# A change to a kernel

A Trainium2 kernel in raw Bass. Each change is traced through the code before it is run; then its result is given, and at the end why.

## The inputs

From the reference program:

~~~python
kernel_name = 'mk_recurrent_d2_jaxref_r8_718d5f'
~~~

The reference program's inputs, by name, type and shape:

~~~text
L0_attn_hidden_states: float32 [1, 1024, 256]
L0_attn_Wq: float32 [256, 2048]
L0_attn_bq: float32 [2048]
L0_attn_Wc: float32 [256, 1]
L0_attn_bc: float32 [1]
L0_attn_Wk: float32 [256, 128]
L0_attn_bk: float32 [128]
L0_attn_Wv: float32 [256, 128]
L0_attn_bv: float32 [128]
L0_attn_Wlk: float32 [256, 2048]
L0_attn_blk: float32 [2048]
L0_attn_Wlv: float32 [256, 2048]
L0_attn_blv: float32 [2048]
L0_attn_qn_w: float32 [128]
L0_attn_kn_w: float32 [128]
L0_attn_sink_k: float32 [16, 128]
L0_attn_sink_v: float32 [16, 128]
L0_attn_Wo: float32 [2048, 256]
L0_attn_bo: float32 [256]
L0_ffn_router_w: float32 [32, 256]
L0_ffn_gate_w: float32 [32, 96, 256]
L0_ffn_up_w: float32 [32, 96, 256]
L0_ffn_down_w: float32 [32, 256, 96]
L1_attn_Wq: float32 [2048, 256]
L1_attn_bq: float32 [2048]
L1_attn_Wk: float32 [512, 256]
L1_attn_bk: float32 [512]
L1_attn_Wv: float32 [512, 256]
L1_attn_bv: float32 [512]
L1_attn_Wo: float32 [256, 2048]
L1_attn_bo: float32 [256]
L1_attn_key_weights: float32 [32]
L1_ffn_weight: float32 [256, 256]
L1_ffn_lora_A: float32 [8, 16, 256]
L1_ffn_lora_B: float32 [8, 256, 16]
L1_ffn_router_w: float32 [8, 256]
~~~

## The kernel

This version passes the check below. Parts that the changes do not touch are left out, as marked.

~~~python
import numpy as np
import concourse.bass as bass
from concourse import mybir
from contextlib import ExitStack
F32 = mybir.dt.float32
BF16 = mybir.dt.bfloat16
FR = mybir.dt.float32r
I32 = mybir.dt.int32
U16 = mybir.dt.uint16
ALU = mybir.AluOpType
ACT = mybir.ActivationFunctionType
AX = mybir.AxisListType.X
P = 128
S = 1024
T = S // P
# ... lines 16 to 27 left out
G1, HPG, HD1 = 8, 4, 64
# ... lines 29 to 32 left out
def ge(eng, sem, value):
    if not isinstance(value, int) or value > 0:
        eng.wait_ge(sem, value)
class Link:
    def __init__(self, eng, sem, base=0):
        self.eng, self.sem, self.count, self.base = eng, sem, 0, base
# ... lines 39 to 57 left out
def build(nc, din, dout):
    with ExitStack() as ctx:
# ... lines 60 to 62 left out
        def sem(name):
            return ctx.enter_context(nc.semaphore(name))
# ... lines 65 to 105 left out
        PS = ctx.enter_context(nc.psum_tensor("PS", [P, 8, 512], F32))
# ... lines 107 to 111 left out
        def load(sp, dst, src):
            sp.dma_start(dst, src).then_inc(consts, 16)
            loads["n"] = loads.get("n", 0) + 1
        def layer_norm(tag, XN, with_loads):
# ... lines 116 to 120 left out
            with nc.Block() as block:
# ... lines 122 to 149 left out
                def _(dve):
# ... lines 151 to 161 left out
                    for t in range(T):
                        nc.vector.tensor_scalar(XN[:, t, :], X[:, t, :], MV[:, t, 0:1], SC[:, 1, t:t + 1],
                                                ALU.subtract, ALU.mult).then_inc(xn_ready, 1)
# ... lines 165 to 174 left out
                def _(act):
                    for t in range(T):
                        act.wait_ge(turned, t + 1)
                        nc.scalar.activation(XNT[:, :, t * P:(t + 1) * P],
                                             PS[:, t % 4, 0:D].rearrange("p (k n) -> p k n", k=KT),
                                             ACT.Copy).then_inc(copied, 1)
        def route(tag, LG, e0, E, K, compress):
# ... lines 182 to 208 left out
            with nc.Block() as block:
# ... lines 210 to 242 left out
                def _(act):
                    if compress:
                        act.wait_ge(c_max, 1)
                        nc.scalar.activation(MROW[0:1, 0:S], MROW[0:1, 0:S], ACT.Exp).then_inc(c_exp, 1)
# ... lines 247 to 249 left out
                    nc.scalar.activation(WT[0:E, :].rearrange("e (j n) -> e j n", j=2), PS[0:E, 1:3, :],
                                         ACT.Copy).then_inc(w_copied, 1)
# ... lines 252 to 265 left out
                def _(dve):
                    v = nc.vector
                    if compress:
# ... lines 269 to 272 left out
                        row = MROW[0:1, 0:S].rearrange("p (c r) -> p c r", r=RB)
# ... lines 274 to 277 left out
                        v.tensor_tensor(row, row, small.unsqueeze(2).to_broadcast([1, C0, RB]),
                                        ALU.subtract).then_inc(c_max, 1)
# ... lines 280 to 290 left out
                    v.tensor_tensor(buf(6), buf(0), each(T8[:, :, 0]), ALU.subtract).then_inc(shifted, 1)
# ... lines 292 to 294 left out
                    src, dst, step = 3, 4, 1
                    while step < E:
# ... lines 297 to 299 left out
                        src, dst, step = dst, src, 2 * step
# ... lines 301 to 342 left out
        MROW = BIG[:, 0:S + P + C0]
# ... lines 344 to 374 left out
        with nc.Block() as block:
            @block.sync
            def _(sp):
                def step(g, p):
                    ge(sp, h_used, UN * (g - 1))
                    sp.dma_start(WG[:, p], din["gate_t"][:, bass.ds(g * QKV, QKV)]
                                 .rearrange("(k p) n -> p k n", p=P)).then_inc(w_loaded[p], 16)
                    sp.dma_start(WU[:, p], din["up_t"][:, bass.ds(g * QKV, QKV)]
                                 .rearrange("(k p) n -> p k n", p=P)).then_inc(w_loaded[p], 16)
                    sp.dma_start(WD[:, p], din["down_t"][bass.ds(g * QKV, QKV), :]
                                 .rearrange("(c p) n -> p c n", p=P)).then_inc(w_loaded[p], 16)
                    for c, a, b, e in pieces:
                        sp.dma_start(WX[a:b, p, c, :],
                                     wt_dram[bass.ds(g * EG + e, 1), :].to_broadcast([b - a, S])
                                     ).then_inc(w_loaded[p], 16)
# ... lines 390 to 395 left out
            def _(pe):
                def down(v, p, c, n, first):
                    pe.wait_ge(h_ready, v + 1)
                    for j in range(4):
                        t = 4 * n + j
                        ins = nc.tensor.matmul(PS[:, t // 2, (t % 2) * D:(t % 2 + 1) * D],
                                               HU[:, n, j * P:(j + 1) * P], WD[:, p, c, :],
                                               start=(first and t % 2 == 0), stop=False, skip_group_check=True)
                    ins.then_inc(h_used, 1)
                def step(g, p):
                    pe.wait_ge(w_loaded[p], (g - p) * (8 * MOE_LOADS) + 16 * MOE_LOADS)
                    for c in range(CH):
                        for n in range(2):
                            v = g * UN + (2 * c + n)
                            s = (2 * c + n) % 2
                            for bank, w, used, done in ((4, WG, g_used, g_done), (5, WU, h_ready, u_done)):
                                ge(pe, used, v - 1)
                                for k in range(KT):
                                    ins = nc.tensor.matmul(PS[:, bank + 2 * s, :], w[:, p, k, c * P:(c + 1) * P],
                                                           XNT[:, k, n * 512:(n + 1) * 512],
                                                           start=(k == 0), stop=(k == KT - 1))
                                ins.then_inc(done, 1)
                            if c or n:
                                q = 2 * c + n - 1
                                down(v - 1, p, q // 2, q % 2, isinstance(g, int) and g == 0 and q < 2)
                            elif not (isinstance(g, int) and g == 0):
                                down(v - 1, 1 - p, CH - 1, 1, False)
# ... lines 423 to 429 left out
            def _(act):
                def step(g):
                    for q in range(UN):
                        v = g * UN + q
                        act.wait_ge(g_done, v + 1)
                        ge(act, h_ready, v - 1)
                        nc.scalar.activation(SG[:, q % 2, :], PS[:, 4 + 2 * (q % 2), :], ACT.Silu).then_inc(g_used, 1)
# ... lines 437 to 444 left out
            def _(dve):
                def step(g, p):
                    dve.wait_ge(w_loaded[p], (g - p) * (8 * MOE_LOADS) + 16 * MOE_LOADS)
                    for q in range(UN):
                        v = g * UN + q
                        c, n = q // 2, q % 2
                        dve.wait_ge(g_used, v + 1)
                        nc.vector.tensor_tensor(SG[:, q % 2, :], SG[:, q % 2, :],
                                                WX[:, p, c, n * 512:(n + 1) * 512], ALU.mult).then_inc(hu_link, 1)
                        dve.wait_ge(hu_link, v + 1)
                        dve.wait_ge(u_done, v + 1)
                        ge(dve, h_used, v - 1)
                        nc.vector.tensor_tensor(HU[:, q % 2, :], SG[:, q % 2, :], PS[:, 5 + 2 * (q % 2), :],
                                                ALU.mult).then_inc(h_ready, 1)
# ... lines 459 to 477 left out
        B_PJ, B_QK, B_S, B_PT, B_CTX = 0, 2, 3, 5, 6
# ... lines 479 to 481 left out
        with nc.Block() as block:
# ... lines 483 to 489 left out
            def _(dve):
# ... lines 491 to 496 left out
                for a in range(2):
                    v.tensor_tensor(C0T[:, :, a * HD0:(a + 1) * HD0], tcos,
                                    wn[:, a:a + 1, :].to_broadcast([P, T, HD0]), ALU.mult)
                    for b in range(2):
                        v.tensor_tensor(S0T[:, :, a * ROPE0 + 32 * b:a * ROPE0 + 32 * b + 32],
                                        tsin[:, :, 32 * b:32 * b + 32],
                                        wn[:, a:a + 1, 32 * (1 - b):32 * (1 - b) + 32].to_broadcast([P, T, 32]),
# ... lines 504 to 506 left out
        def real(h, n):
            return not isinstance(h, int) or 0 <= h < n
        with nc.Block() as block:
            @block.sync
            def _(sp):
                def step(h, p):
                    ge(sp, biased, T * (h - 1))
                    sp.dma_start(WR[:, p], din["w0"][:, bass.ds(h * QKV, QKV)]
                                 .rearrange("(k p) n -> p k n", p=P)).then_inc(wq_loaded[p], 16)
                    sp.dma_start(BR[:, p, :], din["b0"][bass.ds(h, 1), :].to_broadcast([P, QKV])
                                 ).then_inc(wq_loaded[p], 16)
# ... lines 518 to 523 left out
            def _(pe):
                def project(h, p, t):
                    if t == 0:
                        pe.wait_ge(wq_loaded[p], (h - p) * 16 + 32)
                    ge(pe, biased, T * h + t - 1)
                    for k in range(KT):
                        ins = nc.tensor.matmul(PS[:, B_PJ + t % 2, 0:QKV], XNT[:, k, t * P:(t + 1) * P],
                                               WR[:, p, k, :], start=(k == 0), stop=(k == KT - 1))
                    ins.then_inc(projected, 1)
                def turn(h, t):
                    pe.wait_ge(roped, 2 * h + (t // 4 + 1))
                    ge(pe, qkt_ready, T * h + t)
# ... lines 536 to 538 left out
                def scores(h, p, t):
                    b = B_S + t % 2
                    pe.wait_ge(qkt_ready, T * h + t + 1)
                    ge(pe, expd, T * h + t - 1)
# ... lines 543 to 550 left out
                def turn_p(h, t):
                    pe.wait_ge(p_ready, T * h + t + 1)
                    ge(pe, pt_ready, T * h + t)
# ... lines 554 to 557 left out
                def values(h, p, t):
# ... lines 559 to 561 left out
                    if t % 4 == 0:
                        ge(pe, ctx_copied, 2 * h + t // 4 - 1)
# ... lines 564 to 569 left out
                def step(i, p):
                    for t in range(T):
                        if real(i, H0):
                            project(i, p, t)
                        h, u = lagged(i, t, LAG_TURN)
                        if real(h, H0):
                            turn(h, u)
                        h, u = lagged(i, t, LAG_SCORES)
                        if real(h, H0):
                            scores(h, 1 - p if t >= LAG_SCORES else p, u)
                        h, u = lagged(i, t, LAG_TURN_P)
                        if real(h, H0):
                            turn_p(h, u)
                        h, u = lagged(i, t, LAG_VALUES)
                        if real(h, H0):
                            values(h, 1 - p if t >= LAG_VALUES else p, u)
# ... lines 586 to 593 left out
            def _(dve):
                v = nc.vector
                def bias(h, p, t):
                    if t == 0:
                        dve.wait_ge(wq_loaded[p], (h - p) * 16 + 32)
                    ge(dve, ctx_done, T * (h - 2) + min(t + 2, T))
                    dve.wait_ge(projected, T * h + t + 1)
                    v.tensor_tensor(RAW[:, p, t, :], PS[:, B_PJ + t % 2, 0:QKV], BR[:, p, :],
# ... lines 602 to 613 left out
                def rope(h, p, f):
                    n = 2 * h + f
                    dve.wait_ge(swapped, n + 1)
                    ge(dve, turned, T * (h - 1) + 4 * f + 4)
                    tt = slice(4 * f, 4 * f + 4)
# ... lines 619 to 630 left out
                def normalise(h, t):
                    s, u = t % 2, T * h + t
                    dve.wait_ge(expd, u + 1)
                    v.reciprocal(RS[:, s, :], LS[:, s, :]).then_inc(recip_link, 1)
# ... lines 635 to 641 left out
                def step(i, p):
                    for t in range(T):
                        h, u = lagged(i, t, LAG_SCORES + 1)
                        if real(h, H0):
                            normalise(h, u)
                        if real(i, H0):
                            bias(i, p, t)
                        if t == 0 and real(i - 1, H0):
                            rope(i - 1, 1 - p, 0)
                        if t == 4 and real(i - 1, H0):
                            rope(i - 1, 1 - p, 1)
                        h, u = lagged(i, t, LAG_SCORES)
                        if real(h, H0):
                            maxima(h, u)
                        h, u = lagged(i, t, LAG_VALUES + 1)
                        if u % 4 == 3 and real(h, H0):
                            copy_ctx(h, u // 4)
                        if t == 4 and real(i, H0):
                            square_sums(i, p, 0)
                        if t == 0 and real(i - 1, H0):
                            square_sums(i - 1, 1 - p, 1)
# ... lines 663 to 670 left out
            def _(act):
                def square(h, p, f):
                    n = 2 * h + f
                    act.wait_ge(biased, T * h + 4 * f + 4)
                    ge(act, roped, n)
                    tt = slice(4 * f, 4 * f + 4)
# ... lines 677 to 680 left out
                def copy_qk(h, t):
                    act.wait_ge(turned, T * h + t + 1)
                    nc.scalar.activation(QKT[:, :, t * P:(t + 1) * P],
                                         PS[:, B_QK, 0:256].rearrange("p (a n) -> p a n", a=2),
                                         ACT.Copy).then_inc(qkt_ready, 1)
                def exps(h, t):
                    s, u = t % 2, T * h + t
                    act.wait_ge(maxed, u + 1)
                    ge(act, p_turned, u - 1)
# ... lines 690 to 693 left out
                def copy_pt(h, t):
                    s, u = t % 2, T * h + t
                    act.wait_ge(p_turned, u + 1)
                    ge(act, ctx_done, u - 1)
                    lo = 0 if t else P
                    nc.scalar.activation(PT0[:, s, lo:2 * P], PS[:, B_PT, lo:2 * P], ACT.Copy)
                    nc.scalar.activation(PT0[0:C0 + 1, s, 2 * P:3 * P], PS[0:C0 + 1, B_PT, 2 * P:3 * P],
                                         ACT.Copy).then_inc(pt_ready, 1)
                def step(i, p):
                    for t in range(T):
                        h, u = lagged(i, t, LAG_TURN)
                        if real(h, H0):
                            copy_qk(h, u)
                        h, u = lagged(i, t, LAG_SCORES)
                        if real(h, H0):
                            exps(h, u)
                        h, u = lagged(i, t, LAG_TURN_P)
                        if real(h, H0):
                            copy_pt(h, u)
                        if t == 3 and real(i, H0):
                            square(i, p, 0)
                        if t == 7 and real(i, H0):
                            square(i, p, 1)
# ... lines 717 to 724 left out
            def _(pool):
                g = nc.gpsimd
                def scale(h, p, f):
                    n = 2 * h + f
                    link = Link(pool, nrm_link, n * (RSQRT_TENSOR_STEPS + 1))
                    tt = slice(4 * f, 4 * f + 4)
                    pool.wait_ge(summed, n + 1)
                    r = NRM[:, 2, f, :]
                    rsqrt_tensor_steps(g, link, r, NRM[:, 0, f, :], NRM[:, 1, f, :], NRM[:, 3, f, :], NC)
                    x = RAW[:, p, tt, 0:256].rearrange("p t (a d) -> p a t d", a=2)
                    for a in range(2):
                        ins = g.tensor_tensor(x[:, a], x[:, a], r.rearrange("p (a t) -> p a t", a=2)[:, a, :]
                                              .unsqueeze(2).to_broadcast([P, 4, HD0]), ALU.mult)
                    link(ins)
                    sw = TMP[:].rearrange("p a n -> p (a n)")[:, 0:512].rearrange("p (t a d) -> p t a d", t=4, a=2)
                    for a in range(2):
                        for b in range(2):
                            ins = g.tensor_tensor(sw[:, :, a, 32 * b:32 * b + 32],
                                                  x[:, a, :, 32 * (1 - b):32 * (1 - b) + 32],
                                                  S0T[:, tt, a * ROPE0 + 32 * b:a * ROPE0 + 32 * b + 32], ALU.mult)
                    ins.then_inc(swapped, 1)
                def sinks(h, p):
                    ge(pool, scored, T * (h - 1))
                    g.tensor_copy(CK[:, p, C0:C0 + 1], SKT[:, bass.ds(h, 1)]).then_inc(sink_k_set, 1)
                    pool.wait_ge(sink_k_set, h + 1)
                    ge(pool, ctx_done, T * (h - 1))
                    g.tensor_copy(CV[C0:C0 + 1, p, :], SVR[C0:C0 + 1, bass.ds(h * HD0, HD0)]).then_inc(sink_v_set, 1)
                    pool.wait_ge(sink_v_set, h + 1)
                def step(i, p):
                    if real(i - 1, H0):
                        scale(i - 1, 1 - p, 1)
                    if real(i, H0):
                        sinks(i, p)
                        scale(i, p, 0)
# ... lines 759 to 764 left out
        def output(tag, OT, WO, store):
# ... lines 766 to 768 left out
            with nc.Block() as block:
# ... lines 770 to 777 left out
                def _(pe):
                    for t in range(T):
                        ge(pe, used_o, t - 1)
# ... lines 781 to 806 left out
        W16 = BIG[:, 0:S].rearrange("p (j n) -> p j n", j=2)
        AXW = BIG[:, S:2 * S].rearrange("p (j n) -> p j n", j=2)
        with nc.Block() as block:
            @block.tensor
            def _(pe):
# ... lines 812 to 820 left out
                for t in range(T):
                    ge(pe, f_silu, t - 3)
# ... lines 823 to 828 left out
            def _(act):
                act.wait_ge(f_wide, 1)
                nc.scalar.activation(W16, PS[:, 0:2, :], ACT.Copy).then_inc(f_w, 1)
# ... lines 832 to 835 left out
            def _(dve):
                dve.wait_ge(f_w, 1)
                dve.wait_ge(f_ax, 1)
                for j in range(2):
                    nc.vector.scalar_tensor_tensor(out=AXW[:, j, :], in0=PS[:, 2 + j, :], scalar=SCALING1,
# ... lines 841 to 850 stand in the diff
        BR1 = sb1("BR1", [P, 2, QKV])
        KW = sb1("KW", [P, 2, HPG])
        KC = sb1("KC", [P, HPG])
        T1 = sb1("T1", [P, T, 2 * HD1])
        C1T, S1T = T1[:, :, 0:HD1], T1[:, :, HD1:2 * HD1]
        WO1A = sb1("WO1A", [P, NPAIR // 2, D])
        WO1B = XNT[:].rearrange("p k s -> p (k s)").rearrange("p (h n) -> p h n", n=D)
# ... lines 858 to 868 stand in the diff
        q_turned, q_upper, q_split = sem("q1_turned"), sem("q1_upper"), sem("q1_split")
# ... lines 870 to 876 stand in the diff
        NT = 4
        B_PJ, B_O, B_M, B_ST, B_T = 0, 1, 2, 4, 7
        PIECES = []
        for half in range(2):
            for j in range(NT * (half + 1)):
                first = max(half * 512, j * P)
                PIECES.append((half, j, first, (half + 1) * 512 - first,
                               PIECES[-1][4] + PIECES[-1][3] if PIECES else 0))
        NC1 = len(PIECES)
        M_PIECES = [(t, 0, (t + 1) * P, True) for t in range(NT)]
        for t in range(NT, T):
            M_PIECES += [(t, 512, (t - NT + 1) * P, True), (t, 0, 512, False)]
# ... lines 889 to 895 stand in the diff
        SLOT_Q = (10, 11)
        HEADS_Q, HEADS_M, HEADS_MT = 3, 2, 1
# ... lines 898 to 903 stand in the diff
            @block.sync
            def _(sp):
                sp.dma_start(C1T, din["cos1"].rearrange("(t p) d -> p t d", p=P)).then_inc(t1_loaded, 16)
                sp.dma_start(S1T, din["sin1"].rearrange("(t p) d -> p t d", p=P)).then_inc(t1_loaded, 16)
                def load_weights(g, p):
                    if not isinstance(g, int) or g >= 2:
                        sp.wait_ge(biased, T * (g - 1))
                    sp.dma_start(WR1[:, p], din["w1"][:, bass.ds(g * QKV, QKV)]
                                 .rearrange("(k p) n -> p k n", p=P)).then_inc(w1_loaded[p], 16)
                    sp.dma_start(BR1[:, p, :], din["b1"][bass.ds(g, 1), :].to_broadcast([P, QKV])
                                 ).then_inc(w1_loaded[p], 16)
                    sp.dma_start(KW[:, p, :], din["kw"][bass.ds(g, 1), :].to_broadcast([P, HPG])
                                 ).then_inc(w1_loaded[p], 16)
                def step(i, p):
                    for hh in range(HPG):
                        n = HPG * i + hh
                        if hh == 0 and real(i + 1, G1):
                            load_weights(i + 1, 1 - p)
# ... lines 922 to 929 stand in the diff
                sp.dma_start(WO1A[:], wo1[:, 0:NPAIR // 2, :]).then_inc(wo1_loaded, 16)
                with sp.Fori(1, G1 - 2, 2) as i:
                    step(i, 1)
                    step(i + 1, 0)
# ... lines 934 to 939 stand in the diff
                def scores(n, hh, p, c):
                    half, j, first, w, _at = PIECES[c]
                    bank = PS[:, B_ST + c % 3, 0:w]
                    if c == 0:
# ... lines 944 to 955 stand in the diff
                def maxima(n, hh, p, g, c):
                    t, first, w, last = M_PIECES[c]
                    if c == 0:
                        pe.wait_ge(q_split, 2 * n + 1)
                        if hh == 0:
                            pe.wait_ge(k_split, 2 * g + 2)
                    if c == NT:
                        pe.wait_ge(q_split, 2 * n + 2)
                    ge(pe, m_reduced, NC1 * n + c - 1)
                    bank = PS[:, B_M + c % 2, 0:w]
                    ins = nc.tensor.matmul(bank, QH[0:HD1, hh, t * P:(t + 1) * P],
                                           KH[0:HD1, p, first:first + w], start=True, stop=not last)
                    if last:
                        ins = nc.tensor.matmul(bank[:, w - P:w], IDB[:], MASK1[:], start=False, stop=True)
                    ins.then_inc(m_scored, 1)
                def turn_maxima(n, s):
                    pe.wait_ge(m_ready, n + 1)
                    ge(pe, q_split, at_most(2 * (n + HEADS_Q - HEADS_MT - 1) + 1, 2 * NHEAD))
                    nc.tensor.transpose(PS[0:T, B_T, 0:P], MN[:, s, :], ID[:]).then_inc(m_turned, 1)
                def values(n, p, c):
# ... lines 976 to 984 stand in the diff
                def project(g, p, t):
                    if t == 0:
                        pe.wait_ge(w1_scaled, g + 1)
                        ge(pe, q_split, 2 * (HPG * (g - 1) + PJ_HH + HEADS_Q))
                    ge(pe, biased, T * g + t)
                    for k in range(KT):
                        ins = nc.tensor.matmul(PS[:, B_PJ, 0:QKV], XNT[:, k, t * P:(t + 1) * P],
                                               WR1[:, p, k, :], start=(k == 0), stop=(k == KT - 1))
                    ins.then_inc(projected, 1)
                def turn_k(g, b):
                    pe.wait_ge(roped, T * g + NT * (b + 1))
                    if b == 0:
                        ge(pe, m_copied, HPG * (g - 1) + PJ_HH + HEADS_MT + 1)
                    else:
                        pe.wait_ge(biased, T * g + T)
                    for t in range(NT * b, NT * b + NT):
                        ins = nc.tensor.transpose(PS[:, B_PJ if b else B_T, (t % NT) * P:(t % NT + 1) * P],
                                                  ROT1[:, t, NQ - HD1:NQ + HD1], ID[:])
                    ins.then_inc(k_turned, 1)
                def turn_q(h, g, n, slot, b, hh):
                    if b == 0 and hh != PJ_HH:
                        ge(pe, m_copied, n + HEADS_MT + 1)
                    if b == 1:
                        ge(pe, q_split, 2 * h)
                    if hh == PJ_HH:
                        pe.wait_ge(k_split, 2 * g + 1 + b)
                    for t in range(NT * b, NT * b + NT):
                        ins = nc.tensor.transpose(PS[:, B_PJ if b else B_T, (t % NT) * P:(t % NT + 1) * P],
                                                  ROT1[:, t, slot * HD1:(slot + 2) * HD1], ID[:])
                    ins.then_inc(q_turned, 1)
                def step(i, p):
                    for hh in range(HPG):
                        n = HPG * i + hh
                        for c in range(NC1):
                            if real(n, NHEAD):
                                scores(n, hh, p, c)
                            h, k, s, g = head_at(i, p, hh, HEADS_M)
                            if real(h, NHEAD):
                                maxima(h, k, s, g, c)
                            h, k, s, g = head_at(i, p, hh, HEADS_MT)
                            if c == SLOT_MT and real(h, NHEAD):
                                turn_maxima(h, k % 2)
                            h, k, s, g = head_at(i, p, hh, -1)
                            for piece in VALUES_LATE:
                                if c == 0 and real(h, NHEAD):
                                    values(h, s, piece)
                            for piece in VALUES.get(c, []):
                                if real(n, NHEAD):
                                    values(n, p, piece)
                            if hh == PJ_HH and real(i + 1, G1):
                                if c < T:
                                    project(i + 1, 1 - p, c)
                                if c in SLOT_K:
                                    turn_k(i + 1, SLOT_K.index(c))
                            h, k, s, g = head_at(i, p, hh, HEADS_Q)
                            if c in SLOT_Q and real(h, NHEAD):
                                turn_q(h, g, n, k, SLOT_Q.index(c), hh)
                for i in (-1, 0):
                    step(i, i % 2)
                with pe.Fori(1, G1 - 2, 2) as i:
                    step(i, 1)
                    step(i + 1, 0)
                step(G1 - 1, 1)
                step(G1, 0)
            @block.vector
            def _(dve):
                v = nc.vector
                def reduce_maxima(n, s, c):
                    t, _first, w, last = M_PIECES[c]
                    if c == 0:
                        ge(dve, m_turned, n - 1)
                    dve.wait_ge(m_scored, NC1 * n + c + 1)
                    dst = MN[:, s, t:t + 1] if t < NT or not last else MN2[:, s, t - NT:t - NT + 1]
                    v.tensor_reduce(dst, PS[:, B_M + c % 2, 0:w], AX, ALU.max, negate=True).then_inc(m_reduced, 1)
# ... lines 1059 to 1061 left out
                def bias(g, p, t):
                    if t == 0:
                        ge(dve, o_done, 2 * HPG * (g - 1))
                    ge(dve, roped, T * g + t - SWAPS + 1)
                    dve.wait_ge(projected, T * g + t + 1)
                    v.tensor_tensor(V1[:, p, t, 0:HD1], PS[:, B_PJ, NQ + HD1:QKV], BR1[:, p, NQ + HD1:QKV], ALU.add)
                    v.tensor_tensor(RAW1[:, t % SWAPS, :], PS[:, B_PJ, 0:NQ + HD1], BR1[:, p, 0:NQ + HD1],
                                    ALU.add).then_inc(biased, 1)
                def rope(g, t):
                    n = T * g + t
                    if t == 0:
                        ge(dve, q_turned, 2 * HPG * g)
                        ge(dve, k_turned, 2 * g)
                    dve.wait_ge(biased, n + 1)
                    dve.wait_ge(swapped, n + 1)
                    v.tensor_tensor(ROT1[:, t, :].rearrange("p (h d) -> p h d", d=HD1),
                                    RAW1[:, t % SWAPS, :].rearrange("p (h d) -> p h d", d=HD1),
                                    C1T[:, t:t + 1, :].to_broadcast([P, HPG + 1, HD1]), ALU.mult).then_inc(rope_link, 1)
                    dve.wait_ge(rope_link, n + 1)
# ... lines 1081 to 1102 stand in the diff
                        for c in range(NC1):
                            h, k, s, g = head_at(i, p, hh, HEADS_M)
                            if real(h, NHEAD):
                                reduce_maxima(h, k % 2, c)
                            h, k, s, g = head_at(i, p, hh, HEADS_Q - 1)
# ... lines 1108 to 1117 stand in the diff
                                if ROPE_LAG <= c < T + ROPE_LAG:
                                    rope(i + 1, c - ROPE_LAG)
                                for b in range(2):
                                    if c == SLOT_K[b] + 1:
                                        lower_k(i + 1, 1 - p, b)
                            h, k, s, g = head_at(i, p, hh, HEADS_Q)
                            if c == NC1 - 1 and real(h, NHEAD):
# ... lines 1125 to 1133 stand in the diff
                with dve.Fori(1, G1 - 2, 2) as i:
                    step(i, 1)
                    step(i + 1, 0)
                step(G1 - 1, 1)
                step(G1, 0)
            @block.scalar
            def _(act):
                def exps(n, c):
                    half, _j, _first, w, at = PIECES[c]
                    if c in (0, NT):
                        ge(act, o_done, 2 * n - 1 + half)
                    act.wait_ge(scored, NC1 * n + c + 1)
                    nc.scalar.activation(PT[:, at:at + w], PS[:, B_ST + c % 3, 0:w], ACT.Exp).then_inc(expd, 1)
                def copy_maxima(h, s):
# ... lines 1148 to 1163 stand in the diff
                        for c in range(NC1):
                            if real(n, NHEAD):
                                exps(n, c)
# ... lines 1167 to 1172 stand in the diff
                            if c in SLOT_Q and real(h, NHEAD):
                                upper_q(h, k, SLOT_Q.index(c))
                for i in (-1, 0):
                    step(i, i % 2)
                with act.Fori(1, G1 - 2, 2) as i:
# ... lines 1178 to 1183 stand in the diff
                def scale_weights(g, p):
                    pool.wait_ge(w1_loaded[p], (g - p) * 24 + 48)
                    g_.tensor_tensor(KW[:, p, :], KW[:, p, :], KC[:], ALU.mult).then_inc(w1_link, 1)
                    pool.wait_ge(w1_link, g + 1)
                    for cols in [WR1[:, p, k, 0:NQ] for k in range(KT)] + [BR1[:, p, 0:NQ]]:
                        x = cols.rearrange("p (h d) -> p h d", d=HD1)
                        ins = g_.tensor_tensor(x, x, KW[:, p, :].unsqueeze(2).to_broadcast([P, HPG, HD1]), ALU.mult)
                    ins.then_inc(w1_scaled, 1)
                def swap(g, t):
                    n = T * g + t
                    pool.wait_ge(biased, n + 1)
                    ge(pool, roped, n - 1)
                    x = RAW1[:, t % SWAPS, :].rearrange("p (h d) -> p h d", d=HD1)
                    y = TMP[:, t % 2, 0:NQ + HD1].rearrange("p (h d) -> p h d", d=HD1)
                    for b in range(2):
                        ins = g_.tensor_tensor(y[:, :, 32 * b:32 * b + 32], x[:, :, 32 * (1 - b):32 * (1 - b) + 32],
                                               S1T[:, t:t + 1, 32 * b:32 * b + 32].to_broadcast([P, HPG + 1, 32]),
                                               ALU.mult)
                    ins.then_inc(swapped, 1)
                def step(g, p):
                    scale_weights(g, p)
                    for t in range(T):
                        swap(g, t)
                pool.wait_ge(ones_set, 1)
# ... lines 1208 to 1210 left out
                with pool.Fori(2, G1 - 1, 2) as g:
                    step(g, 0)
                    step(g + 1, 1)
        output("out1", OT1, [WO1A[:, c, :] for c in range(NPAIR // 2)] + [WO1B[:, c, :] for c in range(NPAIR // 2)],
               True)
def rope_tables(pos, half, rest, dim):
    inv = (np.float32(1.0) / np.power(np.float32(10000.0), np.arange(half, dtype=np.float32) * np.float32(2.0)
# ... lines 1218 to 1223 left out
def layouts(a):
# ... lines 1225 to 1242 left out
    q = a["L1_attn_Wq"].reshape(G1, HPG * HD1, D)
    k, v = (a[f"L1_attn_W{n}"].reshape(G1, HD1, D) for n in "kv")
    out["w1"] = c(np.concatenate([q, k, v], 1).reshape(G1 * QKV, D).T)
    out["b1"] = c(np.concatenate([a["L1_attn_bq"].reshape(G1, HPG * HD1), a["L1_attn_bk"].reshape(G1, HD1),
                                  a["L1_attn_bv"].reshape(G1, HD1)], 1))
    out["wo1"], out["bo1"] = c(a["L1_attn_Wo"].T), c(a["L1_attn_bo"])
    out["kw"] = c(a["L1_attn_key_weights"].reshape(G1, HPG))
# ... lines 1250 to 1265 left out
    out["cos0"], out["sin0"] = rope_tables(np.arange(S), ROPE0 // 2, HD0 - ROPE0, ROPE0)
    out["cos_e"], out["sin_e"] = rope_tables(ends, ROPE0 // 2, HD0 - ROPE0, ROPE0)
    out["cos1"], out["sin1"] = rope_tables(np.arange(S), HD1 // 2, 0, HD1)
    return out
def kernel(**inputs):
# ... lines 1271 to 1276 left out
    for name, a in layouts({k: _np.asarray(v) for k, v in inputs.items()}).items():
        arrays[f"in_{name}"] = a
        din[name] = nc.dram_tensor(f"in_{name}", a.shape, _mybir.dt.from_np(a.dtype), kind="ExternalInput").ap()
    out = nc.dram_tensor("out", (S, D), F32, kind="ExternalOutput").ap()
    build(nc, din, out)
    r = _run(nc, [arrays], core_ids=[0])
    return r.results[0]["out"].reshape(1, S, D)
~~~

## The check

Each version is built for the chip and then run in the instruction-level simulator with its race detector on. The run must end, and the outputs must be finite and agree with the reference within bounds. A version can fail by a data race, a semaphore race, a deadlock, NaN or inf, wrong values, a read of memory that it has not written, or a refusal by the build. The simulator fills memory that was never written with NaN and refuses most reads of bytes that still belong to an earlier tile. The race detector takes semaphore waits and drains, with what follows from them, as order. Queue order serves between TensorE's matmuls and transposes, except in the row-tile case below; on another engine it does not order a compute instruction's write after an earlier compute instruction's read, whatever the distance. It also counts as data races, when nothing orders them, two engines on one PSUM bank and 32-partition quadrant, reads included; two matmuls from different row tiles of one tiling mode into one bank and quadrant; and two Pool instructions in which different Q7 cores both read or both write the same 16 partitions, the cores being counted from each operand's start partition. A wait on an engine's compute instruction covers its earlier compute instructions. Most reads of SBUF or PSUM bytes last written under another tensor's name are refused, padding included.

## Change 1, to the kernel above

~~~diff
--- before.py
+++ after.py
@@ -841,10 +841,12 @@
                                                    in1=W16[:, j, :], op0=ALU.mult, op1=ALU.mult).then_inc(f_axw, 1)
         layer1_ffn.close()
         sb1 = allocator(ctx)
-        QH, QL = sb1("QH", [HD1 + 1, HPG, S], FR), sb1("QL", [HD1 + 1, HPG, S], FR)
-        KH, KL = sb1("KH", [HD1 + 1, 2, S], FR), sb1("KL", [HD1 + 1, 2, S], FR)
+        QH = sb1("QH", [P, HPG, S], FR)
+        QL = sb1("QL", [HD1 + 1, HPG, S], FR)
+        KHL = sb1("KHL", [P, 2, S], FR)
+        KH = sb1("KH", [HD1 + 1, 2, S], FR)
         PT = sb1("PT", [P, 36 * P])
-        V1 = sb1("V1", [P, 2, T, P])
+        V1 = sb1("V1", [P, 2, T, HD1 + 1])
         RAW1 = sb1("RAW1", [P, 3, QKV - HD1])
         ROT1 = sb1("ROT1", [P, T, QKV - HD1])
         WR1 = sb1("WR1", [P, 2, KT, QKV])
@@ -858,11 +860,13 @@
         MN = sb1("MN", [P, 2, T])
         MN2 = sb1("MN2", [P, 2, T // 2])
         MT = sb1("MT", [T, 2, P], FR)
-        RS1 = sb1("RS1", [HD1, 512])
+        recip_dram = nc.dram_tensor("reciprocals", (1, S), F32, kind="Internal").ap()
+        ROWS = sb1("ROWS", [P, S])
+        SR = sb1("SR", [P, 2, S // P])
         w1_loaded = [sem("w1_loaded_even"), sem("w1_loaded_odd")]
         t1_loaded, wo1_loaded, w1_scaled, w1_link = (sem("t1_loaded"), sem("wo1_loaded"), sem("w1_scaled"),
                                                      sem("w1_scale_link"))
-        ones_set = sem("ones_set")
+        ones_set, o_scaled = sem("ones_set"), sem("o1_scaled")
         projected, biased, swapped = sem("projected1"), sem("biased1"), sem("swapped1")
         rope_link, roped = sem("rope1_link"), sem("roped1")
         k_turned, k_upper, k_split = sem("k1_turned"), sem("k1_upper"), sem("k1_split")
@@ -870,7 +874,9 @@
         m_scored, m_reduced, m_ready = sem("m1_scored"), sem("m1_reduced"), sem("m1_ready")
         m_turned, m_copied, m_loaded = sem("m1_turned"), sem("m1_copied"), sem("m1_loaded")
         scored, expd = sem("scored1"), sem("expd1")
-        o_done, recip_done, o_scaled = sem("o1_done"), sem("recip1_done"), sem("o1_scaled")
+        o_done, o_copied, sum_copied = sem("o1_done"), sem("o1_copied"), sem("sum1_copied")
+        sum_spread, recip_done, recip_stored, recip_loaded = (sem("sum1_spread"), sem("recip1_done"), sem("recip1_row"),
+                                                           sem("recip1_loaded"))
         OT1 = BIG[:].rearrange("p (c s) -> p c s", c=NPAIR)
         NQ = HPG * HD1
         NHEAD = G1 * HPG
@@ -889,7 +895,8 @@
         SLOT_MT = 0
         VALUES = {2: [0], 3: [1], 4: [2], 5: [3], 7: [4, 5], 8: [6], 9: [7], 10: [8], 11: [9]}
         VALUES_LATE = [10, 11]
-        SLOT_SCALE = (6, 1)
+        SLOT_COPY = (6, 1)
+        SLOT_RECIP, SLOT_SCALE = 4, 10
         PJ_HH = 1
         ROPE_LAG = 2
         SLOT_K = (8, 10)
@@ -898,6 +905,8 @@
         SWAPS = 3
         def head_at(i, p, hh, ahead):
             return HPG * i + hh + ahead, (hh + ahead) % HPG, (p + (hh + ahead) // HPG) % 2, i + (hh + ahead) // HPG
+        def sum_row(hh):
+            return slice(HD1, HD1 + 1) if hh % 2 == 0 else slice(HD1 + 32, HD1 + 33)
         def at_most(count, limit):
             return min(count, limit) if isinstance(count, int) else count
         with nc.Block() as block:
@@ -922,8 +931,19 @@
                         h, slot, _s, _g = head_at(i, p, hh, HEADS_MT)
                         if real(h, NHEAD):
                             sp.wait_ge(m_copied, h + 1)
-                            sp.dma_start(QH[HD1:HD1 + 1, slot, :].bitcast(F32),
+                            sp.dma_start(QL[HD1:HD1 + 1, slot, :].bitcast(F32),
                                          MT[0:T, slot % 2, :].bitcast(F32)).then_inc(m_loaded, 16)
+                        h, slot, _s, _g = head_at(i, p, hh, -1)
+                        if real(h, NHEAD):
+                            row = ROWS[sum_row(slot)]
+                            sp.wait_ge(sum_copied, 2 * h + 2)
+                            sp.dma_start(SR[:, 0, :], row).then_inc(sum_spread, 16)
+                            sp.wait_ge(recip_done, h + 1)
+                            sp.dma_start(recip_dram.rearrange("o (p c) -> (o p) c", p=P), SR[:, 1, :]
+                                         ).then_inc(recip_stored, 16)
+                            sp.wait_ge(recip_stored, 16 * h + 16)
+                            sp.dma_start(ROWS[0:HD1, :], recip_dram.to_broadcast([HD1, S])
+                                         ).then_inc(recip_loaded, 16)
                 for i in (-1, 0):
                     step(i, i % 2)
                 wo1 = din["wo1"].rearrange("(h p) n -> p h n", p=P)
@@ -934,6 +954,7 @@
                 sp.wait_ge(biased, T * G1)
                 sp.dma_start(WO1B, wo1[:, NPAIR // 2:NPAIR, :]).then_inc(wo1_loaded, 16)
                 step(G1 - 1, 1)
+                step(G1, 0)
                 sp.wait_ge(wo1_loaded, 32)
             @block.tensor
             def _(pe):
@@ -944,12 +965,11 @@
                         pe.wait_ge(m_loaded, 16 * (n + 1))
                         pe.wait_ge(ones_set, 1)
                     ge(pe, expd, NC1 * n + c - 2)
-                    kh, kl = KH[:, p, j * P:(j + 1) * P], KL[:, p, j * P:(j + 1) * P]
-                    qh, ql = QH[:, hh, first:first + w], QL[:, hh, first:first + w]
                     own = j * P >= half * 512
-                    nc.tensor.matmul(bank, kh, qh, start=True, stop=False)
-                    nc.tensor.matmul(bank, kl, qh, start=False, stop=False)
-                    ins = nc.tensor.matmul(bank, kh, ql, start=False, stop=not own)
+                    nc.tensor.matmul(bank, KHL[:, p, j * P:(j + 1) * P], QH[:, hh, first:first + w],
+                                     start=True, stop=False)
+                    ins = nc.tensor.matmul(bank, KH[:, p, j * P:(j + 1) * P], QL[:, hh, first:first + w],
+                                           start=False, stop=not own)
                     if own:
                         ins = nc.tensor.matmul(bank[:, 0:P], MASK1[:], IDB[:], start=False, stop=True)
                     ins.then_inc(scored, 1)
@@ -976,9 +996,10 @@
                     half, j, first, w, at = PIECES[c]
                     pe.wait_ge(expd, NC1 * n + c + 1)
                     if j == 0:
-                        ge(pe, o_scaled, 2 * n + half)
+                        ge(pe, o_copied, 2 * n + half)
+                        ge(pe, sum_copied, 2 * n + half)
                     end = j == NT * (half + 1) - 1
-                    ins = nc.tensor.matmul(PS[:, B_O, first - half * 512:512], V1[:, p, j, :], PT[:, at:at + w],
+                    ins = nc.tensor.matmul(PS[0:HD1 + 1, B_O, first - half * 512:512], V1[:, p, j, :], PT[:, at:at + w],
                                            start=(j == 0), stop=end)
                     if end:
                         ins.then_inc(o_done, 1)
@@ -1081,22 +1102,30 @@
                     v.tensor_tensor(ROT1[:, t, :], ROT1[:, t, :], TMP[:, t % 2, 0:NQ + HD1], ALU.add)\
                         .then_inc(roped, 1)
                 def lower_k(g, p, b):
-                    dve.wait_ge(k_upper, 2 * g + b + 1)
+                    dve.wait_ge(k_upper, 4 * g + 2 * b + 2)
                     dst = slice(b * 512, b * 512 + 512)
-                    v.tensor_tensor(KL[0:HD1, p, dst], PS[HD1:P, B_PJ if b else B_T, :], KH[0:HD1, p, dst].bitcast(F32),
-                                    ALU.subtract).then_inc(k_split, 1)
+                    v.tensor_tensor(KHL[HD1:P, p, dst], PS[HD1:P, B_PJ if b else B_T, :],
+                                    KH[0:HD1, p, dst].bitcast(F32), ALU.subtract).then_inc(k_split, 1)
                 def lower_q(h, slot, b):
-                    dve.wait_ge(q_upper, 2 * h + b + 1)
+                    dve.wait_ge(q_upper, 4 * h + 2 * b + 2)
                     dst = slice(b * 512, b * 512 + 512)
                     v.tensor_tensor(QL[0:HD1, slot, dst], PS[0:HD1, B_PJ if b else B_T, :],
                                     QH[0:HD1, slot, dst].bitcast(F32), ALU.subtract).then_inc(q_split, 1)
-                def scale(n, pair, hh, half):
+                def rows_of(pair, hh, cols):
+                    return OT1[HD1 * (hh % 2):HD1 * (hh % 2) + HD1, bass.ds(pair, 1), cols]
+                def copy_outputs(n, pair, hh, half):
                     dve.wait_ge(o_done, 2 * n + half + 1)
-                    v.reciprocal(RS1[:], PS[HD1:P, B_O, :]).then_inc(recip_done, 1)
-                    dve.wait_ge(recip_done, 2 * n + half + 1)
-                    v.tensor_tensor(OT1[HD1 * (hh % 2):HD1 * (hh % 2) + HD1, bass.ds(pair, 1),
-                                        half * 512:half * 512 + 512],
-                                    PS[0:HD1, B_O, :].unsqueeze(1), RS1[:].unsqueeze(1), ALU.mult).then_inc(o_scaled, 1)
+                    v.tensor_scalar(rows_of(pair, hh, slice(half * 512, half * 512 + 512)),
+                                    PS[0:HD1, B_O, :].unsqueeze(1), 1.0, None, ALU.mult).then_inc(o_copied, 1)
+                def reciprocals(n):
+                    dve.wait_ge(sum_spread, 16 * n + 16)
+                    ge(dve, o_scaled, n)
+                    v.reciprocal(SR[:, 1, :], SR[:, 0, :]).then_inc(recip_done, 1)
+                def scale(n, pair, hh):
+                    dve.wait_ge(o_copied, 2 * n + 2)
+                    dve.wait_ge(recip_loaded, 16 * n + 16)
+                    v.tensor_tensor(rows_of(pair, hh, slice(0, S)), rows_of(pair, hh, slice(0, S)),
+                                    ROWS[0:HD1, :].unsqueeze(1), ALU.mult).then_inc(o_scaled, 1)
                 def step(i, p):
                     for hh in range(HPG):
                         n = HPG * i + hh
@@ -1108,10 +1137,16 @@
                             if c == 0 and real(h, NHEAD):
                                 lower_q(h, k, 1)
                             h, k, s, g = head_at(i, p, hh, -1)
-                            if c == SLOT_SCALE[1] and real(h, NHEAD):
-                                scale(h, HPG // 2 * i + (hh - 1) // 2, k, 1)
-                            if c == SLOT_SCALE[0] and real(n, NHEAD):
-                                scale(n, HPG // 2 * i + hh // 2, hh, 0)
+                            pair = HPG // 2 * i + (hh - 1) // 2
+                            if real(h, NHEAD):
+                                if c == SLOT_COPY[1]:
+                                    copy_outputs(h, pair, k, 1)
+                                if c == SLOT_RECIP:
+                                    reciprocals(h)
+                                if c == SLOT_SCALE:
+                                    scale(h, pair, k)
+                            if c == SLOT_COPY[0] and real(n, NHEAD):
+                                copy_outputs(n, HPG // 2 * i + hh // 2, hh, 0)
                             if hh == PJ_HH and real(i + 1, G1):
                                 if c < T:
                                     bias(i + 1, 1 - p, c)
@@ -1125,9 +1160,7 @@
                                 lower_q(h, k, 0)
                 v.memset(KC[:], float(HD1) ** -0.5)
                 v.memset(KH[HD1:HD1 + 1, :, :].bitcast(F32), 1.0)
-                v.memset(KL[HD1:HD1 + 1, :, :].bitcast(F32), 0.0)
-                v.memset(QL[HD1:HD1 + 1, :, :].bitcast(F32), 0.0)
-                v.memset(V1[:, :, :, HD1:P], 1.0).then_inc(ones_set, 1)
+                v.memset(V1[:, :, :, HD1:HD1 + 1], 1.0).then_inc(ones_set, 1)
                 dve.wait_ge(t1_loaded, 32)
                 for i in (-1, 0):
                     step(i, i % 2)
@@ -1148,16 +1181,23 @@
                     act.wait_ge(m_turned, h + 1)
                     ge(act, m_loaded, 16 * (h - 1))
                     nc.scalar.activation(MT[:, s, :], PS[0:T, B_T, 0:P], ACT.Copy).then_inc(m_copied, 1)
+                def copy_sums(n, hh, half):
+                    act.wait_ge(o_done, 2 * n + half + 1)
+                    ge(act, sum_spread, 16 * (n - 1))
+                    nc.scalar.activation(ROWS[sum_row(hh), half * 512:half * 512 + 512], PS[HD1:HD1 + 1, B_O, :],
+                                         ACT.Copy).then_inc(sum_copied, 1)
                 def upper_k(g, p, b):
                     ge(act, scored, NC1 * HPG * (g - 1))
                     act.wait_ge(k_turned, 2 * g + b + 1)
-                    nc.scalar.activation(KH[0:HD1, p, b * 512:b * 512 + 512], PS[HD1:P, B_PJ if b else B_T, :],
-                                         ACT.Copy).then_inc(k_upper, 1)
+                    dst, bank = slice(b * 512, b * 512 + 512), B_PJ if b else B_T
+                    nc.scalar.activation(KHL[0:HD1, p, dst], PS[HD1:P, bank, :], ACT.Copy).then_inc(k_upper, 1)
+                    nc.scalar.activation(KH[0:HD1, p, dst], PS[HD1:P, bank, :], ACT.Copy).then_inc(k_upper, 1)
                 def upper_q(h, slot, b):
                     ge(act, scored, NC1 * (h - HPG + 1))
                     act.wait_ge(q_turned, 2 * h + b + 1)
-                    nc.scalar.activation(QH[0:HD1, slot, b * 512:b * 512 + 512], PS[0:HD1, B_PJ if b else B_T, :],
-                                         ACT.Copy).then_inc(q_upper, 1)
+                    for rows in (slice(0, HD1), slice(HD1, P)):
+                        nc.scalar.activation(QH[rows, slot, b * 512:b * 512 + 512], PS[0:HD1, B_PJ if b else B_T, :],
+                                             ACT.Copy).then_inc(q_upper, 1)
                 def step(i, p):
                     for hh in range(HPG):
                         n = HPG * i + hh
@@ -1167,6 +1207,11 @@
                             h, k, s, g = head_at(i, p, hh, HEADS_MT)
                             if c == SLOT_MT and real(h, NHEAD):
                                 copy_maxima(h, k % 2)
+                            h, k, s, g = head_at(i, p, hh, -1)
+                            if c == SLOT_COPY[1] and real(h, NHEAD):
+                                copy_sums(h, k, 1)
+                            if c == SLOT_COPY[0] and real(n, NHEAD):
+                                copy_sums(n, hh, 0)
                             if hh == PJ_HH and c in SLOT_K and real(i + 1, G1):
                                 upper_k(i + 1, 1 - p, SLOT_K.index(c))
                             h, k, s, g = head_at(i, p, hh, HEADS_Q)
@@ -1178,6 +1223,7 @@
                     step(i, 1)
                     step(i + 1, 0)
                 step(G1 - 1, 1)
+                step(G1, 0)
             @block.gpsimd
             def _(pool):
                 g_ = nc.gpsimd
~~~

### Trace

1. Hunks in order.
   - Tensors: QH grows to 128 rows, QL keeps 65, KHL (128 rows) replaces KL, KH keeps 65, and V1 narrows from 128 to 65 columns.
   - RS1 gives way to `recip_dram`, ROWS [128,1024] and SR [128,2,8].
   - New semaphores are o_copied, sum_copied, sum_spread, recip_stored and recip_loaded; recip_done and o_scaled are reused.
   - Slots: SLOT_COPY, SLOT_RECIP=4, SLOT_SCALE=10; `sum_row` is row 64 or 96.
   - SP: the maxima row goes to QL row 64, then spread, store and broadcast DMAs; `step(G1, 0)` is added.
   - PE: two score matmuls replace three; values writes PS[0:65, B_O] and waits on o_copied and sum_copied.
   - DVE: lower_k writes KHL[64:128]; copy_outputs, reciprocals and scale replace the old scale; two memsets go.
   - ACT: copy_sums is added, upper_k and upper_q issue two copies each, and `step(G1, 0)` is added.

2. Space per partition: V1 saves 16·63·4 = 4032 B and RS1 saves 2048 B; ROWS adds 4096 B and SR 64 B. The net is 1920 B less. QH and KHL pay the same per-partition bytes as before.

3. Does the score product still hold? KHL rows 0-63 are kh and rows 64-127 are kl; QH holds qh in both halves. The first matmul gives kh·qh + kl·qh. The second uses 65 rows: kh·ql plus KH row 64, `v.memset(KH[HD1:HD1 + 1...], 1.0)`, times QL row 64, which carries the maxima by DMA. The old three products and the row are all there. The removed zero memsets served rows whose roles are gone: QL row 64 is written by DMA for each head, and scores waits `m_loaded, 16 * (n + 1)`.

4. Are the split counts right? upper_k adds 2 per half, 4 per group. At g=0: b=0 waits 2, b=1 waits 4. At g=7, b=1: 28+2+2 = 32, the total. upper_q at h=31, b=1: 124+4 = 128 = 32·4. DVE thus reads the PSUM bank only after both ACT reads. KHL reuse is held by `scored, NC1*HPG*(g-1)`, after which all group g-2 scores are complete. QL row 64 of slot h%4 is rewritten after m_copied h+1, which follows the transpose issued in head h-1's step, behind scores of h-4 in PE order. These close.

5. B_O sharing: copy_outputs reads partitions 0-63 and copy_sums reads partition 64. The Trainium skill's PSUM page says different quadrants of one bank may be accessed together, so DVE and ACT do not collide. PE starts half 1 of head n at piece 4 after o_copied ≥ 2n+1 and sum_copied ≥ 2n+1; the next head's half 0 waits 2n+2. For n=31, half=1 both need 63. The bank is protected from overwriting. Its output is 65 partitions, and V1 column 64 is 1.0, so row 64 is the sum.

6. Reciprocal chain, head 0: ACT makes sum_copied 1, 2. SP waits 2 and spreads 1024 values to SR[128,8]; sum_spread 16. DVE writes SR[:,1], recip_done 1. SP stores, waits recip_stored 16, broadcasts into ROWS[0:64], recip_loaded 16. DVE scale makes o_scaled 1.
   Head 1: reciprocals waits o_scaled ≥ 1, so SR[:,1], recip_dram and ROWS[0:64] are free of head 0's readers. SP reaches head 1's spread only after recip_done 1, so SR[:,0] is free. Sum rows alternate 64, 96; head 2 reuses row 64 after sum_spread ≥ 16, head 0's full spread. At head 31: sum_copied 64, sum_spread 512, recip_loaded 512. Each DMA semaphore has one transfer in flight before its wait. The chain is ordered.

7. Can slot order deadlock? In step n, SP first loads the maxima of n+1, then serves head n-1. PE issues the late pieces 10 and 11 of n-1 at c=0; ACT copies at c=1 after exps(n,1); DVE copies half 1 at c=1, takes reciprocals at c=4 and scales at c=10. None of the waits up to the reciprocals needs DVE to pass c=4 first. At c=6, DVE and ACT need piece 3, which PE issues at c=5 with m_reduced through c=4. PE's piece 4 at c=7 needs both copies, and PE has scored c=6 by then. For head 31, `step(G1, 0)` gives h = 32-1 = 31 on SP, ACT and DVE; hh=1..3 gives 32 and up, not real. No cycle appears.

8. Operand legality of the new DMAs: the row→SR copy has 1024 elements on each side, p-major, matching `(p c)`. The earlier MT[8,128] to one-row load has the same kind of shape change. ACT copy from PS row 64 to ROWS row 64 or 96 starts on a quadrant boundary.
   lower_k reads PS from partition 64 and KH from 0, but only one of these is in SBUF.

9. Operand legality of scale: `v.tensor_tensor(rows_of(pair, hh, slice(0, S)), rows_of(...), ROWS[0:HD1, :].unsqueeze(1), ALU.mult)`. Do both inputs lie in SBUF, and where do they start? OT1 is a view of BIG in SBUF, starting at `HD1 * (hh % 2)`. ROWS is SBUF, starting at 0. For k = 0 both start at 0. For k = 1, OT1 starts at 64 (quadrant 2) and ROWS at 0 (quadrant 0). The same holds for k = 3.
   The old scale had PS[0:64] and RS1[0:64]: one SBUF input, with only its output moving to 64. The change moved the first input from PSUM into SBUF at the output's partitions. The Trainium skill's VectorE page states that the compiler back end compares the start partitions of a `tensor_tensor`'s SBUF inputs and refuses a difference with NCC_IBIR297. `bass.ds(pair, 1)` is a free-dimension index, so the start partition 64 is static whether pair is a number or a register.

10. Does another line give the upper half its own rows? The broadcast is `ROWS[0:HD1, :]` for every head; rows 64 and 96 hold only sums. No parity selects a ROWS start in scale, so half of all heads issue the mismatched instruction.

11. Weighing: counts, waits, banks and space all close. The mismatched inputs in step 9 do not depend on a schedule and are met while the kernel is built, before any simulated access. The forecast is a refusal by the build, at the scale of an odd head.

Verdict before the run: the build refuses it (chance of passing: 10 in 100).

### Result

The version passed the check.

## Why change 1 passed

A near version failed with a data race:

~~~text
PsumBankConflict: PSUM bank conflict (core 0): PE WRITE(PS) and the earlier Activation READ(PS) both use PSUM bank 1, partitions 64-95, and nothing orders them: the earlier instruction is Activation instruction #812 and engine PE is only synchronized with Activation instructions through #809.
Prior Instruction I-8369 : ACT Activation wait:S[o1_copied]>=1 out=[dt.float32@ROWS_set+65536:[[1024, 1], [1, 512]]] in=[dt.float32@PS_set+262656:[[4096, 1], [1, 512]], 0, 1, 0] func=ActivationFunctionType.Copy  update:S[sum1_copied]++1
[cut]
~~~

From that version to this one:

~~~diff
--- before.py
+++ after.py
@@ -998,4 +998,5 @@
                     if j == 0:
                         ge(pe, o_copied, 2 * n + half)
+                        ge(pe, sum_copied, 2 * n + half)
                     end = j == NT * (half + 1) - 1
                     ins = nc.tensor.matmul(PS[0:HD1 + 1, B_O, first - half * 512:512], V1[:, p, j, :], PT[:, at:at + w],
@@ -1182,5 +1183,5 @@
                     nc.scalar.activation(MT[:, s, :], PS[0:T, B_T, 0:P], ACT.Copy).then_inc(m_copied, 1)
                 def copy_sums(n, hh, half):
-                    act.wait_ge(o_copied, 2 * n + half + 1)
+                    act.wait_ge(o_done, 2 * n + half + 1)
                     ge(act, sum_spread, 16 * (n - 1))
                     nc.scalar.activation(ROWS[sum_row(hh), half * 512:half * 512 + 512], PS[HD1:HD1 + 1, B_O, :],
~~~

The place most easily broken is bank `B_O` (1). Each half is now read by two engines: DVE `copy_outputs` takes partitions 0 to 63 and ACT `copy_sums` takes partition 64. PE reuses the bank for the next half. In `values`, `ge(pe, o_copied, 2 * n + half)` covers the DVE read, and `ge(pe, sum_copied, 2 * n + half)` covers the ACT read.

The near version lacked the second wait. Its message shows the ACT read of bank 1 at partition 64 into `ROWS`, after `o_copied` >= 1, so head 0, half 0. PE was synchronized with ACT only through #809, while the read is #812. The PE write is likely piece 4 of head 0, the first of half 1; the message does not name it. The `o_copied` wait alone said nothing about ACT, whose copy started only after it.

The near version made ACT wait on `o_copied`; this one waits on `o_done`, so both readers may run together. They use different 32-partition quadrants, which the check and the PSUM page both allow. The rule is the check's: two engines on one bank and quadrant need an order. Before the change, DVE alone read `B_O`, and `ge(pe, o_scaled, 2 * n + half)` protected it.

The trace in hindsight. The forecast was wrong. Step 9 read `ROWS[0:HD1, :].unsqueeze(1)` against `OT1` rows at 64 correctly, then took the VectorE page's NCC_IBIR297 as certain in this check's build. That was assumed, and the run shows that this check's build accepted the instruction.

Step 9 also left the page's hang model untried. For an odd head the output starts in quadrant 2. The next DVE instruction is `reduce_maxima` into `MN` at quadrant 0, or for head 29, where no maxima are left, `copy_outputs` of head 30 into `OT1` at quadrant 0. It is held because its output quadrant differs. After head 31 no DVE instruction follows in this block, and the next block's are not printed. By that model the trn2 hang is not exposed up to head 29; the simulator pass does not settle it for a chip.

Step 10's finding on the parity is true but is no fault in this check. Step 7 miscounted: at c=5, `ge(pe, m_reduced, NC1 * n + c - 1)` needs four reductions, c=0 to 3, not "through c=4". Its conclusion stands. Step 5 did close the real risk.

To carry over. When a PSUM bank gains a second reader on another engine, check that the waits before the PE reuse cover both readers. A compiler refusal that a skill page states is not by itself proof that the check's build applies it.
